# Dividing the low-digit one-hots of the degree histogram between the Vector and Scalar engines

A Trainium2 kernel in raw Bass, reviewed for correctness before it was run.

## The reference

~~~python
import numpy as np
import jax
import jax.numpy as jnp
def _softmax(x, axis=-1):
    return jax.nn.softmax(x, axis=axis)
def _gelu(x):
    return jax.nn.gelu(x, approximate=True)
def _silu(x):
    return jax.nn.silu(x)
def _sigmoid(x):
    return jax.nn.sigmoid(x)
def _layernorm(x, axis=-1, eps=1e-05):
    m = jnp.mean(x, axis=axis, keepdims=True)
    v = jnp.var(x, axis=axis, keepdims=True)
    return (x - m) / jnp.sqrt(v + eps)
def _scatter_add(tgt, idx, src, axis=0):
    return tgt.at[idx].add(src)
def _segment_sum(src, seg, n):
    return jax.ops.segment_sum(src, seg, n)
kernel_name = 'mk_gnn_resnorm_d2_gnn_r8_68098b'
def setup_inputs(seed: int=0):
    np.random.seed(seed)
    _w = jnp.asarray
    def _rec_inputs():
        import jax
        import jax.numpy as jnp
        _gk = jax.random.key(seed)
        x = -8.776e-05 + 1 * jax.random.normal(jax.random.fold_in(_gk, 1), (6250, 512), jnp.float32)
        src = jax.random.randint(jax.random.fold_in(_gk, 2), (100000,), 0, 6250, jnp.int32)
        dst = jnp.minimum((6250 * jax.random.uniform(jax.random.fold_in(_gk, 3), (100000,)) ** 2.0).astype(jnp.int32), 49999)
        _o = jnp.argsort(dst, stable=True)
        src = src[_o]
        dst = dst[_o]
        return (x, src, dst)
    x, src, dst = _rec_inputs()
    def _L0_gnn_setup():
        import jax, jax.numpy as jnp
        import numpy as np
        def _gcn_conv(x, edge_index, W, b):
            N = x.shape[0]
            loops = jnp.arange(N, dtype=edge_index.dtype)
            src = jnp.concatenate([edge_index[0], loops])
            dst = jnp.concatenate([edge_index[1], loops])
            deg = jax.ops.segment_sum(jnp.ones_like(dst, dtype=x.dtype), dst, num_segments=N)
            dinv = jnp.where(deg > 0, jax.lax.rsqrt(deg), 0.0)
            norm = dinv[src] * dinv[dst]
            xw = x @ W
            msgs = norm[:, None] * xw[src]
            out = jax.ops.segment_sum(msgs, dst, num_segments=N)
            return out + b
        key = jax.random.key(seed)
        ks = jax.random.split(key, 8)
        N, E = (1250, 20000)
        IN, OUT, TC = (512, 512, 256)
        x = jax.random.normal(ks[0], (N, IN), dtype=jnp.float32)
        t_emb = jax.random.normal(ks[1], (TC,), dtype=jnp.float32)
        edge_index = jax.random.randint(ks[2], (2, E), 0, N, dtype=jnp.int64)
        W = jax.random.normal(ks[3], (IN, OUT), dtype=jnp.float32) / np.sqrt(IN)
        b = jnp.zeros((OUT,), dtype=jnp.float32)
        Wt = jax.random.normal(ks[4], (TC, OUT), dtype=jnp.float32) / np.sqrt(TC)
        bt = jnp.zeros((OUT,), dtype=jnp.float32)
        return {'x': x, 't_emb': t_emb, 'edge_index': edge_index, 'W': W, 'b': b, 'Wt': Wt, 'bt': bt}
    _L0_gnn_all = _L0_gnn_setup()
    _L0_gnn_in = {k: v for k, v in _L0_gnn_all.items() if k in ('t_emb', 'W', 'b', 'Wt', 'bt')}
    del _L0_gnn_all
    def _L1_gnn_setup():
        import jax, jax.numpy as jnp
        import numpy as np
        N_NODES = 6250
        N_EDGES = 100000
        D_IN = 512
        D_OUT = 512
        def sage_conv(x, src, dst, Wl, Wr, b, num_nodes):
            msg = x[src]
            summed = jax.ops.segment_sum(msg, dst, num_segments=num_nodes)
            cnt = jax.ops.segment_sum(jnp.ones((src.shape[0],), dtype=x.dtype), dst, num_segments=num_nodes)
            mean = summed / jnp.maximum(cnt, 1.0)[:, None]
            return mean @ Wl.T + x @ Wr.T + b
        key = jax.random.key(seed)
        ks = jax.random.split(key, 8)
        s = 1.0 / np.sqrt(D_IN)
        x = jax.random.normal(ks[0], (N_NODES, D_IN), dtype=jnp.float32)
        edge_index = jax.random.randint(ks[1], (2, N_EDGES), 0, N_NODES, dtype=jnp.int64)
        Wl1 = jax.random.normal(ks[2], (D_OUT, D_IN), dtype=jnp.float32) * s
        Wr1 = jax.random.normal(ks[3], (D_OUT, D_IN), dtype=jnp.float32) * s
        b1 = jnp.zeros((D_OUT,), dtype=jnp.float32)
        Wl2 = jax.random.normal(ks[4], (D_IN, D_OUT), dtype=jnp.float32) * s
        Wr2 = jax.random.normal(ks[5], (D_IN, D_OUT), dtype=jnp.float32) * s
        b2 = jnp.zeros((D_IN,), dtype=jnp.float32)
        return {'x': x, 'edge_index': edge_index, 'Wl1': Wl1, 'Wr1': Wr1, 'b1': b1, 'Wl2': Wl2, 'Wr2': Wr2, 'b2': b2}
    _L1_gnn_all = _L1_gnn_setup()
    _L1_gnn_in = {k: v for k, v in _L1_gnn_all.items() if k in ('Wl1', 'Wr1', 'b1', 'Wl2', 'Wr2', 'b2')}
    del _L1_gnn_all
    return {'x': x, 'src': src, 'dst': dst, 'L0_gnn_t_emb': _L0_gnn_in['t_emb'], 'L0_gnn_W': _L0_gnn_in['W'], 'L0_gnn_b': _L0_gnn_in['b'], 'L0_gnn_Wt': _L0_gnn_in['Wt'], 'L0_gnn_bt': _L0_gnn_in['bt'], 'L1_gnn_Wl1': _L1_gnn_in['Wl1'], 'L1_gnn_Wr1': _L1_gnn_in['Wr1'], 'L1_gnn_b1': _L1_gnn_in['b1'], 'L1_gnn_Wl2': _L1_gnn_in['Wl2'], 'L1_gnn_Wr2': _L1_gnn_in['Wr2'], 'L1_gnn_b2': _L1_gnn_in['b2']}
def reference(x, src, dst, L0_gnn_t_emb, L0_gnn_W, L0_gnn_b, L0_gnn_Wt, L0_gnn_bt, L1_gnn_Wl1, L1_gnn_Wr1, L1_gnn_b1, L1_gnn_Wl2, L1_gnn_Wr2, L1_gnn_b2):
    import jax
    import jax.numpy as jnp
    def _L0_gnn_ref(x, t_emb, edge_index, W, b, Wt, bt):
        import jax, jax.numpy as jnp
        import numpy as np
        def _gcn_conv(x, edge_index, W, b):
            N = x.shape[0]
            loops = jnp.arange(N, dtype=edge_index.dtype)
            src = jnp.concatenate([edge_index[0], loops])
            dst = jnp.concatenate([edge_index[1], loops])
            deg = jax.ops.segment_sum(jnp.ones_like(dst, dtype=x.dtype), dst, num_segments=N)
            dinv = jnp.where(deg > 0, jax.lax.rsqrt(deg), 0.0)
            norm = dinv[src] * dinv[dst]
            xw = x @ W
            msgs = norm[:, None] * xw[src]
            out = jax.ops.segment_sum(msgs, dst, num_segments=N)
            return out + b
        h = _gcn_conv(x, edge_index, W, b)
        time_emb = t_emb @ Wt + bt
        return h + time_emb
    def _L1_gnn_ref(x, edge_index, Wl1, Wr1, b1, Wl2, Wr2, b2):
        import jax, jax.numpy as jnp
        import numpy as np
        N_NODES = 6250
        N_EDGES = 100000
        D_IN = 512
        D_OUT = 512
        def sage_conv(x, src, dst, Wl, Wr, b, num_nodes):
            msg = x[src]
            summed = jax.ops.segment_sum(msg, dst, num_segments=num_nodes)
            cnt = jax.ops.segment_sum(jnp.ones((src.shape[0],), dtype=x.dtype), dst, num_segments=num_nodes)
            mean = summed / jnp.maximum(cnt, 1.0)[:, None]
            return mean @ Wl.T + x @ Wr.T + b
        src, dst = (edge_index[0], edge_index[1])
        n = x.shape[0]
        h = sage_conv(x, src, dst, Wl1, Wr1, b1, n)
        h = jax.nn.relu(h)
        return sage_conv(h, src, dst, Wl2, Wr2, b2, n)
    edge_index = jnp.stack([src, dst])
    x = _layernorm(x + _L0_gnn_ref(x, L0_gnn_t_emb, edge_index, L0_gnn_W, L0_gnn_b, L0_gnn_Wt, L0_gnn_bt), axis=-1)
    x = _layernorm(x + _L1_gnn_ref(x, edge_index, L1_gnn_Wl1, L1_gnn_Wr1, L1_gnn_b1, L1_gnn_Wl2, L1_gnn_Wr2, L1_gnn_b2), axis=-1)
    return x
_drawn_inputs = setup_inputs
def setup_inputs(seed=0):
    import zlib
    import numpy as np
    out = dict(_drawn_inputs(seed))
    spreads = {'L0_gnn_b': (0.0, 0.1),
     'L0_gnn_bt': (0.0, 0.1),
     'L1_gnn_b1': (0.0, 0.1),
     'L1_gnn_b2': (0.0, 0.1)}
    factors = {}
    for name, (base, spread) in spreads.items():
        noise = np.random.default_rng([zlib.crc32(name.encode()), seed]).standard_normal(out[name].shape)
        drawn = base * np.exp(spread * noise) if base else spread * noise
        out[name] = jnp.asarray(drawn.astype(out[name].dtype))
    for name, factor in factors.items():
        out[name] = (out[name] * factor).astype(out[name].dtype)
    return out
~~~

## The kernel before

This version passed the check below.

Parts that the change does not touch are left out, as marked.

~~~python
import concourse.bass as bass
from concourse import mybir
from contextlib import ExitStack
def gnn_resnorm(nc, x, src, dst, t_emb, w0, b0, wt, bt, wl1t, wr1t, b1, wl2t, wr2t, b2, out):
    fp32, bf16 = mybir.dt.float32, mybir.dt.bfloat16
    i32, i16 = mybir.dt.int32, mybir.dt.int16
    ALU, ACT = mybir.AluOpType, mybir.ActivationFunctionType
    N, D = x.shape
    E = src.shape[0]
    P = 128
    T = -(-N // P)
    TAIL = N - (T - 1) * P
    KD = D // P
    KE = t_emb.shape[0] // P
    EPS = 1e-5
    H = P // 2
    WT = 2 * T
    WIN_BITS = 127
    assert WT + 1 <= WIN_BITS
    CH = 2
    GROUP = CH * P
    SLOTS = 8
    HR = 4
    FRONT = SLOTS * GROUP
    REAL = -(-(FRONT + E) // GROUP)
    NBLK = -(-REAL // SLOTS)
    NG = NBLK * SLOTS
    assert NBLK % 2 == 0
    STEP = 2 * FRONT
    NC = NG * CH
    QC = 8
    CQ = NC // QC
    NW = NG // HR
    assert NW < P
    SB = -(-NG // P)
    PR = 1
    SUMS = 2
    HID = 2
    LAG = 3
    FIN_AT, DEV_AT, NORM_AT = 3, 4, 6
    NL = 3
    EC = -(-E // P)
    CAP = 23
    NODE = 4
    DW = P // NODE
    KEYS = NODE * T
    CB = 4
    TX = T + 1
    WX = 2 * TX
    PAD = 20000
    MOST = FRONT + CAP * EC
    B0MAX = 2 * (MOST // STEP)
    CCOLS = -(-MOST // P) + CB
    CTILES = T + 3
    BATCH_BITS = 2 ** 11 - 1
    BLOCK_BITS = 255
    assert NL * NBLK <= BLOCK_BITS
    assert DW * (-(-CCOLS // CB) + 1) <= BATCH_BITS
    XL = 2 + -(-(T - 2) // 8)
    SORT_GAP, LOADS_GAP = 3600, 7600
    ROUNDS_PER_HALF, ROUNDS_PER_END = 4 / 3, 0.64
    assert MOST < 2 ** 15 and NW + 1 < P
    COUNT_BLOCKS = DW // 2
    BATCHES, AHEAD = 4, 2
    assert BATCHES == 2 * AHEAD
    DENSE_BLOCKS = -(-T // 2)
    OWN0 = 2 * DENSE_BLOCKS
    assert COUNT_BLOCKS + DENSE_BLOCKS + B0MAX < NBLK and OWN0 + 1 < CTILES
    GMAX = DW * (-(-CCOLS // CB) + 1)
    TWOS = [(t, min(2, T // 7 - t % (T // 7))) for t in range(T) if t % (T // 7) % 2 == 0]
    PAIRS = len(TWOS) // 7
    assert len(TWOS) == 7 * PAIRS
    HB = 34
    EPAD = NG * GROUP
    NB, BT = 7, T // 7
    assert EC % HB == 0 and NB * BT == T and EC // HB % 2 == 1
    assert CQ * QC == NC and CQ <= P and EPAD > FRONT + P * EC
    ctx = ExitStack()
    with ctx:
        def sb(name, shape, dt, scope=ctx):
            return scope.enter_context(nc.sbuf_tensor(name, shape, dt))
        def pb(name, shape, dt):
            return ctx.enter_context(nc.psum_tensor(name, shape, dt))
        def sem(name):
            return ctx.enter_context(nc.semaphore(name))
        src_rows = nc.dram_tensor("src_rows", [NG, GROUP], i32, kind="Internal").ap()
        dst_rows = nc.dram_tensor("dst_rows", [NG, GROUP], i32, kind="Internal").ap()
        table0 = nc.dram_tensor("table0", [T * P, D], fp32, kind="Internal").ap()
        rows32 = [nc.dram_tensor(f"rows32_{n}", [T * P, D], fp32, kind="Internal").ap() for n in range(1, NL)]
        tables = [table0] + rows32
        X = sb("X", [P, T, D], fp32)
        idx_tab = sb("idx_tab", [P, (NBLK + 2) * SLOTS * CH], i16)
        dst_tab = sb("dst_tab", [P, NC], i16)
        dst_end = sb("dst_end", [P, 2 * CH], fp32)
        win_base = sb("win_base", [P, WT + 2], fp32)
        ended = sb("ended", [1, 1 + NG], i32)
        halves = sb("halves", [1, 2 + NW], i32)
# ... lines 98 to 100 left out
        b_all = sb("b_all", [P, D], fp32)
        ones = sb("ones", [P, P], fp32)
        ident = sb("ident", [P, P], fp32)
        iota_row = sb("iota_row", [P, P], bf16)
        iota_key = sb("iota_key", [P, KEYS], bf16)
        zeros = sb("zeros", [P, P], bf16)
# ... lines 107 to 110 left out
        sqsum = sb("sqsum", [P, T], fp32)
        eps = sb("eps", [P, 1], fp32)
        unsorted = sb("unsorted", [1, 8], i32)
        start_blk = sb("start_blk", [1, 1], i32)
        counts = sb("counts", [P, CTILES, P], i16)
        cbuf = sb("cbuf", [P, P], fp32)
        lifted = sb("lifted", [P, 1], fp32)
        dense_first = sb("dense_first", [1, DW + 1], i32)
        dense_shift = sb("dense_shift", [1, DW + 1], i32)
        dense_seq = sb("dense_seq", [1, 2 * (DW + 1)], i32)
        key_base = sb("key_base", [P, DW + 1], fp32)
        idx_ring = sb("idx_ring", [P, 2 * SLOTS * CH], i32)
        early = ExitStack()
        dst_nat = sb("dst_nat", [P, EC], i32, early)
        dst_next = sb("dst_next", [P, EC], i32, early)
        late_ext = sb("late_ext", [P, EC], i32, early)
        dst_ext = sb("dst_ext", [P, EC], i32, early)
        dst_hi_i = sb("dst_hi_i", [P, EC], i32, early)
        dst_lo_i = sb("dst_lo_i", [P, EC], i32, early)
        dst_hi = sb("dst_hi", [P, EC], bf16, early)
        dst_lo = sb("dst_lo", [P, EC], bf16, early)
        iota_lo = sb("iota_lo", [P, P, HB], bf16, early)
        oh_lo = sb("oh_lo", [P, 2, P, HB], bf16, early)
        oh_hi = sb("oh_hi", [P, 2, TX, HB], bf16, early)
        falls = sb("falls", [P, EC], bf16, early)
        fall_sum = sb("fall_sum", [P, 1], fp32, early)
        hpad = sb("hpad", [1, EPAD - E - FRONT], i32, early)
        early.close()
        mid = ExitStack()
        dst_f = sb("dst_f", [P, NC], fp32, mid)
        ended_f = sb("ended_f", [P, SB * P], fp32, mid)
        assert 4 * NC <= 4 * SLOTS * CH * H
        stage = sb("stage", [P, 2, BT, D], fp32, mid)
        cnt = sb("cnt", [P, TX], fp32, mid)
        hist_rows = sb("hist_rows", [P, P], fp32, mid)
        deg = sb("deg", [P, T], fp32, mid)
        n_w = sb("n_w", [P, TX, 2], fp32, mid)
        end_w = sb("end_w", [P, WX], fp32, mid)
        grp_f = sb("grp_f", [P, 2, WX], fp32, mid)
        grp_i = sb("grp_i", [P, WT], i32, mid)
        grp_s = sb("grp_s", [P, WT], i32, mid)
        end_g = sb("end_g", [P, WT], fp32, mid)
        first_i = sb("first_i", [P, 2], i32, mid)
        first_f = sb("first_f", [P, 3], fp32, mid)
        iota_w = sb("iota_w", [P, WX], fp32, mid)
        iota_s = sb("iota_s", [P, SB], fp32, mid)
        pick = sb("pick", [P, SB + 2, WT], fp32, mid)
        ended_s = sb("ended_s", [P, SB], fp32, mid)
        ended_h = sb("ended_h", [P, 1], fp32, mid)
# ... lines 160 to 177 left out
        W = (W_left, W_right)
# ... lines 179 to 186 left out
        sort_tile = sb("sort_tile", [P, EC], fp32, sort)
        sort_skip = sb("sort_skip", [P, EC], fp32, sort)
        before = sb("before", [P, P], fp32, sort)
        not_before = sb("not_before", [P, P], fp32, sort)
# ... lines 191 to 196 left out
        loads = ExitStack()
        loads_gap = sb("loads_gap", [P, LOADS_GAP], fp32, loads)
        src_nat = sb("src_nat", [P, QC, P], i32, loads)
        drow_nat = sb("drow_nat", [P, QC, P], i32, loads)
# ... lines 201 to 203 left out
        src_f = sb("src_f", [P, QC, P], fp32, loads)
        drow_f = sb("drow_f", [P, QC, P], fp32, loads)
        loads.close()
        raw = sb("raw", [P, SLOTS, CH, D], fp32)
        columns = ExitStack()
        src_i = sb("src_i", [P, CCOLS], i32, columns)
        part_i = sb("part_i", [P, CCOLS], i32, columns)
        columns.close()
        sources = ExitStack()
        oh_src = sb("oh_src", [P, BATCHES * P, CB], bf16, sources)
        sources.close()
        hbuf = sb("hbuf", [P, HID, D], fp32)
        selfT = sb("selfT", [P, D], fp32)
        selfbuf = sb("selfbuf", [P, D], fp32)
        sum_ps = pb("sum_ps", [P, SUMS * D], fp32)
        aggT_ps = pb("aggT_ps", [P, D], fp32)
        selfT_ps = pb("selfT_ps", [P, D], fp32)
        prod_ps = pb("prod_ps", [P, PR * D], fp32)
        root_ps = pb("root_ps", [P, D], fp32)
        iota_ps = pb("iota_ps", [P, D], fp32)
        dense_ps = pb("dense_ps", [P, D], fp32)
        hist_ps = root_ps
        dense_rng_ps = dense_ps
        tmp_ps = [prod_ps, sum_ps[:, D:2 * D], iota_ps, sum_ps[:, 0:D]]
        names = """edges_copied pad_made dst_loaded x_loaded consts_made oh_ready oh_used hist_done hist_copied hist_turned deg_made
            total_ps rows_loaded rows_cast src_ps dst_ps tabs_made loads_done bias_ps b0_made b0_all_ps bias_made x_biased ended_made
            staged_act staged_dve stage_stored0 stage_stored1 wl_loaded wr_loaded chain oh_made
            self_loaded sum_ready half_taken agg_ready aggT_done aggT_ready prod_ready prod_read next_made next_used
            own_added selfT_done selfT_ready root_ready root_added root_taken
            mean_ready squares_made rstd_ready norm_ready x_stored h_stored h_ready x_reloaded idx_copied
            out_stored start_made ranges_ps ranges_made c_made c_used c_ready c_taken cbuf_ready dense_done last_sum ended_ps ended_copied base_ps rel_made b_loaded end_copied b2_added slot_claimed x_tail_zero""".split()
        names += """order_read order_ps order_known sort_loaded sort_consts sort_oh_made sort_ranked sort_placed
            sort_counted sort_scattered sort_taken sort_read sort_made sort_done""".split()
        S = {n: sem(n) for n in names}
        slot_full = [sem(f"slot_full{n}") for n in range(SLOTS)]
        slot_read = [sem(f"slot_read{n}") for n in range(SLOTS)]
        block = ctx.enter_context(nc.Block())
        X2 = X[:, :, :].rearrange("p t d -> p (t d)")
        def tile_of_x(t1):
            return X2[:, bass.ds(t1 * D - D, D)]
        def free_again(n, L, uses):
            return L * (n == SLOTS - 1) + 1 + uses
        def rows_of(t1):
            return bass.ds((t1 % T) * P, P)
        def counts_read(L):
            return (0, OWN0, OWN0 + T + 2)[L]
        def first_block(eng):
            eng.wait_ge(S["start_made"], 1)
            return eng.value_load(start_blk[0:1, 0:1], min_val=0, max_val=B0MAX)
        def each_block(eng, b0, L, part, step=1):
            begin = (NBLK - b0) * L
            with eng.Fori(begin & BLOCK_BITS, begin + (NBLK - b0), step) as i:
                part(i, nc.s_assert_within(i + (b0 - begin), 0, NBLK - 1,
                                           skip_runtime_bounds_check_because="the blocks from the first one on"))
# ... lines 258 to 304 left out
        def load_columns(eng, buf, skip):
            for p0, p1 in ((0, P // 16 * 14), (P // 16 * 14, P - 1)):
                eng.dma_start(buf[p0:p1, :], dst[p0 * EC + skip:p1 * EC + skip].rearrange("(p c) -> p c", c=EC)
                              ).then_inc(S["dst_loaded"], 16)
            left = E - (P - 1) * EC - skip
            eng.dma_start(buf[P - 1:P, 0:left], dst[E - left:E].rearrange("(a c) -> a c", a=1)
                          ).then_inc(S["dst_loaded"], 16)
            eng.wait_ge(S["pad_made"], 1)
            eng.dma_start(buf[P - 1:P, left:EC], hpad[0:1, 0:EC - left]).then_inc(S["dst_loaded"], 16)
        @block.sync
        def _(sp):
            load_columns(sp, dst_nat, 0)
            full = E // GROUP * GROUP
            for rows, edges in ((src_rows, src), (dst_rows, dst)):
                flat = rows.rearrange("g e -> (g e)")
                sp.dma_start(flat[FRONT:FRONT + full].rearrange("(g e) -> g e", e=GROUP),
                             edges[0:full].rearrange("(g e) -> g e", e=GROUP)).then_inc(S["edges_copied"], 16)
                sp.dma_start(flat[FRONT + full:FRONT + E].rearrange("(a e) -> a e", a=1),
                             edges[full:E].rearrange("(a e) -> a e", a=1)).then_inc(S["edges_copied"], 16)
                sp.dma_start(flat[FRONT + E:EPAD].rearrange("(a e) -> a e", a=1),
                             hpad[0:1, 0:EPAD - E - FRONT]).then_inc(S["edges_copied"], 16)
                sp.dma_start(flat[0:FRONT].rearrange("(a g e) -> a g e", a=1, e=GROUP),
                             hpad[0:1, 0:GROUP].unsqueeze(1).to_broadcast([1, SLOTS, GROUP])).then_inc(S["edges_copied"], 16)
            sp.wait_ge(S["x_tail_zero"], 1)
            sp.dma_start(X[0:TAIL, T - 2, :], x[(T - 1) * P:N, :]).then_inc(S["x_loaded"], 16)
            sp.dma_start(X[:, T - 1, :], x[0:P, :]).then_inc(S["x_loaded"], 16)
            for a in range(0, T - 2, 8):
                many = min(8, T - 2 - a)
                sp.dma_start(X[:, a:a + many, :],
                             x[(a + 1) * P:(a + 1 + many) * P, :].rearrange("(t p) d -> p t d", p=P)
                             ).then_inc(S["x_loaded"], 16)
            sp.wait_ge(S["edges_copied"], 8 * 16)
            sp.wait_ge(S["order_known"], 1)
            with sp.If(sp.value_load(unsorted[0:1, 0:1], min_val=0, max_val=EPAD) > 0):
                sp.wait_ge(S["hist_done"], 1)
                for rows, buf in ((src_rows, sort_src), (dst_rows, sort_dst)):
                    flat = rows.rearrange("g e -> (g e)")
                    sp.dma_start(buf[:, :],
                                 flat[FRONT:FRONT + P * EC].rearrange("(p c) -> p c", p=P)).then_inc(S["sort_loaded"], 16)
                sp.wait_ge(S["sort_done"], 2)
            sp.nop()
# ... lines 346 to 404 left out
        def _(pool):
            nc.gpsimd.memset(hpad[0:1, :], PAD).then_inc(S["pad_made"], 1)
            nc.gpsimd.memset(X[:, T - 2, :], 0.0).then_inc(S["x_tail_zero"], 1)
            nc.gpsimd.memset(lifted[:, :], float(T * P))
# ... lines 409 to 423 left out
            nc.gpsimd.iota(iota_row[:, :], [[1, P]], base=0, channel_multiplier=0,
                           allow_small_or_imprecise_dtypes=True).then_inc(S["consts_made"], 1)
            pool.wait_ge(S["consts_made"], 1)
            nc.gpsimd.affine_select(out=lifted[:, :], in_=lifted[:, :], compare_op=ALU.is_ge, fill=0.0, base=-CAP,
                                    pattern=[[0, 1]], channel_multiplier=1)
            nc.gpsimd.affine_select(out=ident[:, :], in_=ident[:, :], compare_op=ALU.not_equal, fill=1.0, base=0,
                                    pattern=[[-1, P]], channel_multiplier=1).then_inc(S["consts_made"], 1)
            pool.wait_ge(S["hist_done"], 1)
            nc.gpsimd.iota(key_base[:, :], [[KEYS, DW + 1]], base=-P * T, channel_multiplier=0,
                           allow_small_or_imprecise_dtypes=True)
# ... lines 434 to 437 left out
            nc.gpsimd.iota(iota_s[:, :], [[P, SB]], base=0, channel_multiplier=1,
                           allow_small_or_imprecise_dtypes=True).then_inc(S["consts_made"], 1)
            pool.wait_ge(S["order_known"], 1)
            with pool.If(pool.value_load(unsorted[0:1, 0:1], min_val=0, max_val=EPAD) > 0):
                pool.wait_ge(S["edges_copied"], 8 * 16)
                nc.gpsimd.affine_select(out=before[:, :], in_=ones[:, :], compare_op=ALU.is_gt, fill=0.0, base=0,
                                        pattern=[[1, P]], channel_multiplier=-1)
# ... lines 445 to 462 left out
            for L in range(NL):
# ... lines 464 to 470 left out
                def gather(i, half):
                    pool.wait_ge(S["idx_copied"], i + 1)
                    for n in range(SLOTS):
                        pool.wait_ge(slot_read[n], i + free_again(n, L, 0))
                        pool.sem_inc(S["slot_claimed"], 1)
                        for j in range(CH):
                            at = (half * SLOTS + n) * CH + j
                            nc.gpsimd.indirect_dma_start(
                                out=raw[:, n, j, :], out_offset=None, in_=tables[L][:, :],
                                in_offset=bass.IndirectOffsetOnAxis(ap=idx_ring[:, at:at + 1], axis=0),
                            ).then_inc(slot_full[n], 16)
                def two_blocks(i, b):
                    gather(i, 0)
                    gather(i + 1, 1)
                each_block(pool, b0, L, two_blocks, 2)
        @block.vector
        def _(dve):
            v = nc.vector
            count = [0]
            def link(ins):
                count[0] += 1
                ins.then_inc(S["chain"], 1)
                dve.wait_ge(S["chain"], count[0])
            dve.sem_inc(S["prod_read"], PR + LAG)
            dve.sem_inc(S["agg_ready"], 1)
            dve.sem_inc(S["root_added"], 1 + LAG)
            dve.sem_inc(S["x_biased"], LAG)
            dve.sem_inc(S["mean_ready"], LAG)
            dve.sem_inc(S["rstd_ready"], LAG)
            dve.wait_ge(S["dst_loaded"], 16 * 8)
            dve.wait_ge(S["consts_made"], 2)
            link(v.tensor_scalar(late_ext[:, :], dst_nat[:, :], float(P), lifted[:, 0:1], ALU.is_lt, ALU.mult))
            link(v.tensor_tensor(dst_ext[:, :], dst_nat[:, :], late_ext[:, :], ALU.add))
            v.scalar_tensor_tensor(falls[:, :], dst_ext[:, :], 0.0, dst_next[:, :], ALU.add, ALU.is_gt,
                                   accum_out=fall_sum[:, :]).then_inc(S["order_read"], 1)
            v.tensor_scalar(dst_hi_i[:, :], dst_ext[:, :], 7, None, ALU.arith_shift_right)
            link(v.tensor_scalar(dst_lo_i[:, :], dst_ext[:, :], P - 1, None, ALU.bitwise_and))
            v.tensor_copy(dst_hi[:, :], dst_hi_i[:, :])
            link(v.tensor_copy(dst_lo[:, :], dst_lo_i[:, :]))
            dve.wait_ge(S["consts_made"], 1)
            dve.wait_ge(S["order_ps"], 1)
            v.tensor_copy(unsorted[0:1, 0:1], aggT_ps[0:1, 0:1]).then_inc(S["order_known"], 1)
            def one_hots(b, half):
                dve.wait_ge(S["oh_used"], b + 1)
                lo_b = dst_lo[:, bass.ds(b * HB, HB)].unsqueeze(1).to_broadcast([P, P, HB])
                hi_b = dst_hi[:, bass.ds(b * HB, HB)].unsqueeze(1).to_broadcast([P, TX, HB])
                v.tensor_tensor(oh_lo[:, half, :, :], iota_lo[:, :, :], lo_b, ALU.is_equal)
                v.tensor_tensor(oh_hi[:, half, :, :], iota_lo[:, 0:TX, :], hi_b,
                                ALU.is_equal).then_inc(S["oh_ready"], 1)
            with dve.Fori(0, EC // HB - 1, 2) as b:
                one_hots(b, 0)
                one_hots(b + 1, 1)
            one_hots(EC // HB - 1, 0)
            dve.wait_ge(S["hist_done"], 1)
            dve.wait_ge(S["edges_copied"], 8 * 16)
            v.tensor_copy(hist_rows[0:TX, :], hist_ps[0:TX, 0:P]).then_inc(S["hist_copied"], 1)
            dve.wait_ge(S["hist_turned"], 1)
            v.tensor_copy(deg[:, 0:T - 1], selfT_ps[:, 1:T])
            link(v.tensor_copy(cnt[:, :], selfT_ps[:, 0:TX]))
            link(v.tensor_tensor(deg[:, T - 1:T], cnt[:, 0:1], cnt[:, T:TX], ALU.add))
            v.tensor_scalar(dinv[:, :], deg[:, :], 1.0, None, ALU.add).then_inc(S["deg_made"], 1)
            link(v.tensor_scalar(rcnt[:, :], deg[:, :], 1.0, None, ALU.max))
            link(v.reciprocal(rcnt[:, :], rcnt[:, :]))
            dve.wait_ge(S["deg_made"], 2)
            v.reciprocal(dinv[:, :], dinv[:, :]).then_inc(S["deg_made"], 1)
            def group_starts():
                dve.wait_ge(S["total_ps"], 1)
                v.tensor_copy(n_w[:, :, 0], tmp_ps[0][:, 0:TX])
                link(v.tensor_copy(n_w[:, :, 1], tmp_ps[1][:, 0:TX]))
                n_of = n_w[:, :, :].rearrange("p t h -> p (t h)")
                link(v.tensor_tensor_scan(end_w[:, :], ones[:, 0:WX], n_of, 0.0, ALU.mult, ALU.add))
                link(v.tensor_scalar(grp_f[:, 0, :], end_w[:, :], float(FRONT), None, ALU.add))
                v.tensor_scalar(grp_f[:, 1, :], grp_f[:, 0, :], -1.0, None, ALU.add)
                link(v.tensor_copy(first_i[:, 0:1], grp_f[:, 0, 1:2]))
                link(v.tensor_tensor(grp_f[:, 0, :], grp_f[:, 0, :], n_of, ALU.subtract))
                link(v.tensor_scalar(first_i[:, 1:2], first_i[:, 0:1], STEP.bit_length() - 1, None, ALU.arith_shift_right))
                v.tensor_scalar(start_blk[:, :], first_i[0:1, 1:2], 2.0, None, ALU.mult).then_inc(S["start_made"], 1)
                v.tensor_scalar(first_f[:, 0:1], first_i[:, 1:2], float(2 * SLOTS), None, ALU.mult)
                link(v.tensor_scalar(first_f[:, 1:2], first_i[:, 1:2], float(2 * SLOTS // HR), None, ALU.mult))
                dve.wait_ge(S["consts_made"], 3)
            def sort_edges():
                dve.wait_ge(S["order_known"], 1)
                with dve.If(dve.value_load(unsorted[0:1, 0:1], min_val=0, max_val=EPAD) > 0):
                    dve.wait_ge(S["sort_loaded"], 32)
                    dve.wait_ge(S["sort_consts"], 1)
                    v.tensor_scalar(sort_tile_i[:, :], sort_dst[:, :], float(P), lifted[:, 0:1], ALU.is_lt,
                                    ALU.mult).then_inc(S["sort_made"], 1)
                    dve.wait_ge(S["sort_made"], 1)
                    v.tensor_tensor(sort_dst[:, :], sort_dst[:, :], sort_tile_i[:, :], ALU.add).then_inc(S["sort_made"], 1)
# ... lines 560 to 565 left out
                    v.tensor_scalar(sort_skip[:, :], sort_tile[:, :], float(WX), float(2 * EPAD), ALU.is_ge,
                                    ALU.mult).then_inc(S["sort_done"], 1)
                    dve.wait_ge(S["sort_done"], 1)
                    with dve.Fori(0, EC) as c:
                        col = bass.ds(c, 1)
                        v.tensor_scalar(sort_oh[:, :], iota_w[:, :], sort_tile[:, col], None,
                                        ALU.is_equal).then_inc(S["sort_oh_made"], 1)
                        v.tensor_copy(edge_val[:, 0:1], sort_src[:, col])
                        v.tensor_copy(edge_val[:, 1:2], sort_dst[:, col])
# ... lines 575 to 617 left out
            def biases():
                dve.wait_ge(S["bias_ps"], 1)
                dve.wait_ge(S["consts_made"], 2)
                v.tensor_copy(bin_row[0:1, :], selfT_ps[0:1, :]).then_inc(S["b0_made"], 1)
            def tile_end_counts():
# ... lines 623 to 641 left out
            def ranges():
# ... lines 643 to 669 left out
                v.scalar_tensor_tensor(dense_shift[:, :], dense_f[0:1, 4, :], float(-CB), dense_f[0:1, 5, :], ALU.mult,
                                       ALU.add).then_inc(S["ranges_made"], 1)
            dve.wait_ge(S["deg_made"], 3)
            dve.wait_ge(S["x_loaded"], 16 * XL)
            for n, (first, many) in enumerate(TWOS):
                b = first // BT
                if b >= 2 and first % BT == 0:
                    dve.wait_ge((S["stage_stored0"], S["stage_stored1"])[b % 2], 16 * PAIRS * (b // 2))
                if many == 2:
                    t = first + 1
                    v.tensor_scalar(stage[:, b % 2, t % BT, :], X[:, t, :], dinv[:, t:t + 1], None,
                                    ALU.mult).then_inc(S["staged_dve"], 1)
                if n == 1:
                    group_starts()
# ... lines 684 to 708 left out
            def dense_batch(w, g, shift):
# ... lines 710 to 714 left out
                v.scalar_tensor_tensor(
                    oh_key[:, bass.ds((g & (BATCHES - 1)) * KEYS, KEYS), :], iota_key[:, :].unsqueeze(2).to_broadcast([P, KEYS, CB]),
                    key_base[:, bass.ds(w, 1)], key[:, bass.ds(c, CB)].unsqueeze(1).to_broadcast([P, KEYS, CB]),
                    ALU.add, ALU.is_equal).then_inc(S["c_made"], 1)
            def count_edges(i, half):
                w = i * 2 + half
# ... lines 721 to 744 left out
            def finish(L, t1):
# ... lines 746 to 758 left out
                v.tensor_scalar(column(sums, t1), column(sums, t1), -1.0 / D, None,
                                ALU.mult).then_inc(S["mean_ready"], 1)
            def add_halves(L, w1, h):
                if h == 0:
# ... lines 763 to 782 left out
            def norm(L, t1):
# ... lines 784 to 787 left out
                v.tensor_scalar(tile_of_x(t1), tile_of_x(t1), column(sums, t1), column(root, t1), ALU.add,
                                ALU.mult).then_inc(S["norm_ready"], 1)
            def targets_of_end(L, end, base, half):
                g = dve.value_load(end_at[0:1, bass.ds(end, 1)], min_val=0, max_val=REAL - 1)
# ... lines 792 to 799 left out
            for L in range(NL):
# ... lines 801 to 817 left out
                def half_block(which, cols, read, times):
                    dve.wait_ge(read, times)
                    v.tensor_tensor(
                        oh[:, which * HR:(which + 1) * HR, :, :].rearrange("p n j e -> p (n j) e"),
                        iota_ps[:, 0:H].unsqueeze(1).to_broadcast([P, HR * CH, H]),
                        dst_rel[:, cols].unsqueeze(2).to_broadcast([P, HR * CH, H]),
                        ALU.is_equal).then_inc(S["oh_made"], 1)
                def groups(i, b):
                    ends = halves_before(mybir.EngineType.DVE, b)
# ... lines 827 to 850 left out
                    dve.wait_ge(S["x_reloaded"], 16 * T)
                if L > 0:
                    dve.wait_ge(S["b_loaded"], 16 * L)
                each_block(dve, b0, L, groups)
                if L == 1:
                    finish(L, T - 1)
                    finish(L, T)
                else:
                    norm(L, T - 2)
                    finish(L, T - 1)
                    norm(L, T - 1)
                    finish(L, T)
                    norm(L, T)
        @block.scalar
        def _(act):
            a = nc.scalar
            act.sem_inc(S["h_stored"], 16 * (HID + LAG))
            act.sem_inc(S["aggT_ready"], LAG)
            act.sem_inc(S["c_taken"], 2)
            act.sem_inc(S["squares_made"], LAG)
            act.sem_inc(S["root_taken"], LAG)
            load_columns(act, dst_next, 1)
            act.wait_ge(S["consts_made"], 1)
            a.activation(sqsum[:, 0:1], eps[:, 0:1], ACT.Sqrt)
            act.wait_ge(S["deg_made"], 1)
            a.activation(dinv[:, :], dinv[:, :], ACT.Sqrt).then_inc(S["deg_made"], 1)
            act.wait_ge(S["deg_made"], 3)
            act.wait_ge(S["x_loaded"], 16 * XL)
            def edge_tables():
                act.wait_ge(S["src_ps"], 1)
                a.activation(idx_tab[:, 0:4 * CQ], tmp_ps[0][:, 0:4 * CQ], ACT.Copy)
                a.activation(idx_tab[:, 4 * CQ:NC], tmp_ps[1][:, 0:NC - 4 * CQ], ACT.Copy).then_inc(S["tabs_made"], 1)
                act.wait_ge(S["dst_ps"], 1)
                a.activation(dst_f[:, 0:4 * CQ], tmp_ps[2][:, 0:4 * CQ], ACT.Copy)
                a.activation(dst_f[:, 4 * CQ:NC], tmp_ps[3][:, 0:NC - 4 * CQ], ACT.Copy).then_inc(S["tabs_made"], 1)
            for n, (first, many) in enumerate(TWOS):
                b = first // BT
                if b >= 2 and first % BT == 0:
                    act.wait_ge((S["stage_stored0"], S["stage_stored1"])[b % 2], 16 * PAIRS * (b // 2))
                a.activation(stage[:, b % 2, first % BT, :], X[:, first, :], ACT.Copy,
                             scale=dinv[:, first:first + 1]).then_inc(S["staged_act"], 1)
                if n == 12:
                    edge_tables()
            act.wait_ge(S["tabs_made"], 1)
            b0 = first_block(act)
            a.activation(idx_tab[:, NC:NC + 2 * SLOTS * CH], idx_tab[:, bass.ds(b0 * (SLOTS * CH), 2 * SLOTS * CH)],
                         ACT.Copy).then_inc(S["tabs_made"], 1)
            act.wait_ge(S["tabs_made"], 3)
            def next_indices(to_half, of_block):
# ... lines 900 to 902 left out
            def next_counts(t1):
                a.activation(cbuf[:, :], counts[:, :, :].rearrange("p t n -> p (t n)")[:, bass.ds(t1 * P - P, P)], ACT.Copy,
                             scale=1.0).then_inc(S["cbuf_ready"], 1)
            for blk in range(2):
                next_indices(blk, b0 + blk)
# ... lines 908 to 954 left out
            def deviation(L, t1):
# ... lines 956 to 961 left out
                a.activation(column(root, t1), column(sqsum, t1), ACT.Sqrt, scale=1.0 / D,
                             bias=eps[:, 0:1]).then_inc(S["root_taken"], 1)
            def rectify(L, t1):
                act.wait_ge(S["prod_read"], t1 + (T * L + PR + LAG))
                act.wait_ge(S["h_stored"], t1 * 16 + 16 * LAG)
                a.activation(hidden(t1), tile_of_x(t1), ACT.Relu).then_inc(S["h_ready"], 1)
            for L in range(NL):
# ... lines 969 to 1003 left out
                if L == 1:
                    act.wait_ge(S["root_ready"], T + 1)
                    act.dma_start(W[1][:, :, :], wr2t.rearrange("(k p) d -> p k d", p=P)).then_inc(S["wr_loaded"], 16)
                    act.wait_ge(S["root_added"], T + 1 + LAG)
                    act.dma_start(b_all[:, :], b2.rearrange("(a d) -> a d", a=1).to_broadcast([P, D])
                                  ).then_inc(S["b_loaded"], 16)
                    act.wait_ge(S["h_stored"], 16 * (1 + HID + LAG))
# ... lines 1011 to 1020 left out
                        act.wait_ge(S["dense_done"], OWN0)
                        next_counts(1)
                        take_own(1)
            act.wait_ge(S["self_loaded"], 16 * own_loads(3))
        @block.tensor
        def _(pe):
            mm = nc.tensor.matmul
            def clear(bank, cols):
                return mm(bank[:, 0:cols], zeros[:, :], zeros[:, 0:1].to_broadcast([P, cols]), start=True, stop=False,
                          skip_group_check=True)
            pe.sem_inc(S["oh_used"], 2)
            pe.sem_inc(S["c_used"], BATCHES)
            pe.sem_inc(S["aggT_done"], 1)
            pe.sem_inc(S["root_ready"], 1)
            for n in range(SLOTS - 1):
                pe.sem_inc(slot_read[n], 1)
            pe.sem_inc(S["next_used"], 2)
            pe.sem_inc(S["prod_ready"], LAG)
            pe.wait_ge(S["consts_made"], 2)
            pe.wait_ge(S["order_read"], 1)
            mm(aggT_ps[0:1, 0:1], fall_sum[:, :], ones[:, 0:1], start=True, stop=True).then_inc(S["order_ps"], 1)
            clear(hist_ps, P)
            def count(b, half):
                pe.wait_ge(S["oh_ready"], b + 1)
                for c in range(HB):
                    last = mm(hist_ps[0:TX, 0:P], oh_hi[:, half, :, c], oh_lo[:, half, :, c], start=False, stop=False,
                              skip_group_check=True)
                last.then_inc(S["oh_used"], 1)
            with pe.Fori(0, EC // HB - 1, 2) as b:
                count(b, 0)
                count(b + 1, 1)
            count(EC // HB - 1, 0)
            mm(hist_ps[:, 0:P], zeros[:, :], zeros[:, 0:P], start=False, stop=True,
               skip_group_check=True).then_inc(S["hist_done"], 1)
            pe.wait_ge(S["hist_copied"], 1)
            nc.tensor.transpose(selfT_ps[:, 0:TX], hist_rows[0:TX, :], ident[0:TX, 0:TX]).then_inc(S["hist_turned"], 1)
            pe.wait_ge(S["deg_made"], 1)
            for h in range(2):
                total = mm(tmp_ps[h][:, 0:TX], ones[h * H:(h + 1) * H, :], cnt[h * H:(h + 1) * H, :], start=True, stop=True)
            total.then_inc(S["total_ps"], 1)
            pe.wait_ge(S["consts_made"], 3)
            mm(dense_rng_ps[0:1, 0:DW + 1], cnt[:, 0:1], node_mask[:, :], start=True, stop=True).then_inc(S["ranges_ps"], 1)
            pe.wait_ge(S["order_known"], 1)
            with pe.If(pe.value_load(unsorted[0:1, 0:1], min_val=0, max_val=EPAD) > 0):
                clear(aggT_ps, WX)
                with pe.Fori(0, EC) as c:
                    pe.wait_ge(S["sort_oh_made"], c + 1)
                    mm(aggT_ps[:, 0:WX], before[:, :], sort_oh[:, :], start=False, stop=True,
                       skip_group_check=True).then_inc(S["sort_ranked"], 1)
# ... lines 1070 to 1084 left out
            pe.wait_ge(S["ended_copied"], 1)
            mm(hist_ps[:, 0:SB * P], ones[0:1, :], ended_f[0:1, :], start=True, stop=True).then_inc(S["base_ps"], 1)
            pe.wait_ge(S["loads_done"], 16 * (3 + 2 * KE))
            for k in range(KE):
                mm(selfT_ps[0:2, :], tcol[:, k, :], late_wt[:, k, :], start=(k == 0), stop=False)
            mm(selfT_ps[0:2, :], ones[0:2, 0:2], bin_row[0:2, :], start=False, stop=True).then_inc(S["bias_ps"], 1)
            pe.wait_ge(S["b0_made"], 1)
            mm(selfT_ps[:, :], ones[0:1, :], bin_row[0:1, :], start=True, stop=True).then_inc(S["b0_all_ps"], 1)
            pe.wait_ge(S["tabs_made"], 2)
            b0 = first_block(pe)
# ... lines 1095 to 1236 left out
_INS = ['x', 'src', 'dst', 'L0_gnn_t_emb', 'L0_gnn_W', 'L0_gnn_b', 'L0_gnn_Wt', 'L0_gnn_bt', 'L1_gnn_Wl1', 'L1_gnn_Wr1',
        'L1_gnn_b1', 'L1_gnn_Wl2', 'L1_gnn_Wr2', 'L1_gnn_b2']
_TRANSPOSED = ('L1_gnn_Wl1', 'L1_gnn_Wr1', 'L1_gnn_Wl2', 'L1_gnn_Wr2')
def build(nc, arrays):
    args = [nc.dram_tensor(f"in_{n}", arrays[f"in_{n}"].shape, mybir.dt.from_np(arrays[f"in_{n}"].dtype),
                           kind="ExternalInput").ap() for n in _INS]
    out = nc.dram_tensor("out_0", arrays["in_x"].shape, mybir.dt.float32, kind="ExternalOutput").ap()
# ... lines 1244 to 1256 left out
~~~

## The change

The in-degree histogram multiplies one-hots of the high and low digits of each target, 34 columns a batch, and the Vector engine used to build all of them. The change hands the last nine low-digit columns of every batch to the otherwise idle Scalar engine, which forms |l - lo| with Abs and then relu(1 - |l - lo|), exactly 1 at the match and 0 elsewhere. The Vector engine prepares the negated digits once in `lo_neg` and keeps the other 25 columns. The tensor engine waits for both producers, and `LOADS_GAP` grows so that the early row loads stay clear of the two new buffers.

~~~diff
--- before.py
+++ after.py
@@ -56,9 +56,9 @@
     BLOCK_BITS = 255
     assert NL * NBLK <= BLOCK_BITS
     assert DW * (-(-CCOLS // CB) + 1) <= BATCH_BITS
     XL = 2 + -(-(T - 2) // 8)
-    SORT_GAP, LOADS_GAP = 3600, 7600
+    SORT_GAP, LOADS_GAP = 3600, 8360
     ROUNDS_PER_HALF, ROUNDS_PER_END = 4 / 3, 0.64
     assert MOST < 2 ** 15 and NW + 1 < P
     COUNT_BLOCKS = DW // 2
     BATCHES, AHEAD = 4, 2
@@ -69,9 +69,9 @@
     GMAX = DW * (-(-CCOLS // CB) + 1)
     TWOS = [(t, min(2, T // 7 - t % (T // 7))) for t in range(T) if t % (T // 7) % 2 == 0]
     PAIRS = len(TWOS) // 7
     assert len(TWOS) == 7 * PAIRS
-    HB = 34
+    HB, LO_ACT = 34, 9
     EPAD = NG * GROUP
     NB, BT = 7, T // 7
     assert EC % HB == 0 and NB * BT == T and EC // HB % 2 == 1
     assert CQ * QC == NC and CQ <= P and EPAD > FRONT + P * EC
@@ -131,8 +131,10 @@
         dst_lo = sb("dst_lo", [P, EC], bf16, early)
         iota_lo = sb("iota_lo", [P, P, HB], bf16, early)
         oh_lo = sb("oh_lo", [P, 2, P, HB], bf16, early)
         oh_hi = sb("oh_hi", [P, 2, TX, HB], bf16, early)
+        lo_neg = sb("lo_neg", [P, EC // HB, LO_ACT], fp32, early)
+        lo_off = sb("lo_off", [P, LO_ACT, P], bf16, early)
         falls = sb("falls", [P, EC], bf16, early)
         fall_sum = sb("fall_sum", [P, 1], fp32, early)
         hpad = sb("hpad", [1, EPAD - E - FRONT], i32, early)
         early.close()
@@ -224,9 +226,9 @@
         dense_ps = pb("dense_ps", [P, D], fp32)
         hist_ps = root_ps
         dense_rng_ps = dense_ps
         tmp_ps = [prod_ps, sum_ps[:, D:2 * D], iota_ps, sum_ps[:, 0:D]]
-        names = """edges_copied pad_made dst_loaded x_loaded consts_made oh_ready oh_used hist_done hist_copied hist_turned deg_made
+        names = """edges_copied pad_made dst_loaded x_loaded consts_made oh_ready oh_used lo_known lo_off_made lo_made hist_done hist_copied hist_turned deg_made
             total_ps rows_loaded rows_cast src_ps dst_ps tabs_made loads_done bias_ps b0_made b0_all_ps bias_made x_biased ended_made
             staged_act staged_dve stage_stored0 stage_stored1 wl_loaded wr_loaded chain oh_made
             self_loaded sum_ready half_taken agg_ready aggT_done aggT_ready prod_ready prod_read next_made next_used
             own_added selfT_done selfT_ready root_ready root_added root_taken
@@ -504,18 +506,20 @@
             v.scalar_tensor_tensor(falls[:, :], dst_ext[:, :], 0.0, dst_next[:, :], ALU.add, ALU.is_gt,
                                    accum_out=fall_sum[:, :]).then_inc(S["order_read"], 1)
             v.tensor_scalar(dst_hi_i[:, :], dst_ext[:, :], 7, None, ALU.arith_shift_right)
             link(v.tensor_scalar(dst_lo_i[:, :], dst_ext[:, :], P - 1, None, ALU.bitwise_and))
+            v.tensor_scalar(lo_neg[:, :, :], dst_lo_i[:, :].rearrange("p (b c) -> p b c", c=HB)[:, :, HB - LO_ACT:HB], -1.0, None,
+                            ALU.mult).then_inc(S["lo_known"], 1)
             v.tensor_copy(dst_hi[:, :], dst_hi_i[:, :])
             link(v.tensor_copy(dst_lo[:, :], dst_lo_i[:, :]))
             dve.wait_ge(S["consts_made"], 1)
             dve.wait_ge(S["order_ps"], 1)
             v.tensor_copy(unsorted[0:1, 0:1], aggT_ps[0:1, 0:1]).then_inc(S["order_known"], 1)
             def one_hots(b, half):
                 dve.wait_ge(S["oh_used"], b + 1)
-                lo_b = dst_lo[:, bass.ds(b * HB, HB)].unsqueeze(1).to_broadcast([P, P, HB])
+                lo_b = dst_lo[:, bass.ds(b * HB, HB - LO_ACT)].unsqueeze(1).to_broadcast([P, P, HB - LO_ACT])
                 hi_b = dst_hi[:, bass.ds(b * HB, HB)].unsqueeze(1).to_broadcast([P, TX, HB])
-                v.tensor_tensor(oh_lo[:, half, :, :], iota_lo[:, :, :], lo_b, ALU.is_equal)
+                v.tensor_tensor(oh_lo[:, half, :, 0:HB - LO_ACT], iota_lo[:, :, 0:HB - LO_ACT], lo_b, ALU.is_equal)
                 v.tensor_tensor(oh_hi[:, half, :, :], iota_lo[:, 0:TX, :], hi_b,
                                 ALU.is_equal).then_inc(S["oh_ready"], 1)
             with dve.Fori(0, EC // HB - 1, 2) as b:
                 one_hots(b, 0)
@@ -871,8 +875,22 @@
             act.sem_inc(S["root_taken"], LAG)
             load_columns(act, dst_next, 1)
             act.wait_ge(S["consts_made"], 1)
             a.activation(sqsum[:, 0:1], eps[:, 0:1], ACT.Sqrt)
+            act.wait_ge(S["lo_known"], 1)
+            def last_one_hots(b, half):
+                act.wait_ge(S["oh_used"], b + 1)
+                for c in range(LO_ACT):
+                    off = a.activation(lo_off[:, c, :], iota_row[:, :], ACT.Abs,
+                                       bias=lo_neg[:, bass.ds(b, 1), c:c + 1].rearrange("p b c -> p (b c)"))
+                off.then_inc(S["lo_off_made"], 1)
+                act.wait_ge(S["lo_off_made"], b + 1)
+                a.activation(oh_lo[:, half, :, HB - LO_ACT:HB].rearrange("p l c -> p c l"), lo_off[:, :, :], ACT.Relu,
+                             scale=-1.0, bias=ones[:, 0:1]).then_inc(S["lo_made"], 1)
+            with act.Fori(0, EC // HB - 1, 2) as b:
+                last_one_hots(b, 0)
+                last_one_hots(b + 1, 1)
+            last_one_hots(EC // HB - 1, 0)
             act.wait_ge(S["deg_made"], 1)
             a.activation(dinv[:, :], dinv[:, :], ACT.Sqrt).then_inc(S["deg_made"], 1)
             act.wait_ge(S["deg_made"], 3)
             act.wait_ge(S["x_loaded"], 16 * XL)
@@ -1041,8 +1059,9 @@
             mm(aggT_ps[0:1, 0:1], fall_sum[:, :], ones[:, 0:1], start=True, stop=True).then_inc(S["order_ps"], 1)
             clear(hist_ps, P)
             def count(b, half):
                 pe.wait_ge(S["oh_ready"], b + 1)
+                pe.wait_ge(S["lo_made"], b + 1)
                 for c in range(HB):
                     last = mm(hist_ps[0:TX, 0:P], oh_hi[:, half, :, c], oh_lo[:, half, :, c], start=False, stop=False,
                               skip_group_check=True)
                 last.then_inc(S["oh_used"], 1)
~~~

## The check

The check is the build for the chip, then a run in the instruction-level simulator with its race detector on. The run must end, and the outputs must be finite and agree with the reference within bounds. The ways it can end:

A. it passes
B. a data race: two accesses to the same memory (SBUF, PSUM or DRAM) that nothing orders, a PSUM bank conflict among them
C. a semaphore race: a wait that different increments can meet, or an increment or clear that is not ordered with a wait and can change what the wait sees
D. deadlock or hang: instructions wait on each other for ever, whether the build finds the cycle, the simulator stops, or the run times out
E. NaN or inf turns up in an output or on the way
F. wrong values: finite, but they differ from the reference by more than the check allows
G. a read of memory that was never written or still holds another tile's data, or an access out of bounds
H. the build refuses the kernel: no space, an operand or instruction that the hardware rules do not allow, or a check of the builder such as low-precision accumulation
I. the chip stops the program with an error

## The review, before the run

Sizes used: T=49, TX=50, EC=782, HB=34, so 23 batches. By sizes alone, early buffers run to byte 54808 of their region at the end of `oh_hi`. `lo_neg` adds 828 bytes and `lo_off` adds 2304, by sizes alone ending at 57940.

**SBUF overlay (least trust, with `lo_off` reuse).** The new buffers take 3132 bytes, but `LOADS_GAP` moves `src_nat` up by 760*4 = 3040. The new layout therefore needs about 100 bytes of slack that the old one had past `oh_hi`. Some sizes before `loads` are not shown. If `raw` starts at 24576 (an `oh` of 4096, two weights of 8192 and two rows of 2048, which is a guess), `src_nat` moves from 54976 to 58016, clear of 57940. `falls` and `hpad` already lay under the row buffers in that guess. Their uses end before `order_known`, except for the `hpad` copies counted by `edges_copied`. By rough sum the end of `loads` is near 212,000 bytes, below about 208 KiB. Moving `loads` up adds nothing above it.

**Later tenants of the new bytes.** The visible sort loads wait for `hist_done`, and so does the pool work. PE now waits `lo_made >= b + 1` in all 23 batches before that increment, so the last reads of `lo_neg` and `lo_off` are over.

**`oh_lo`, two writers.** DVE writes columns 0:25 and ACT writes 25:34, disjoint bytes in each 68-byte row. Both wait `oh_used >= b + 1`. With the initial 2, batch b needs counts 0..b-2 finished, which frees its half. PE waits for both `oh_ready` and `lo_made`. A detector that compared only bounding ranges would object, but a byte-exact one has nothing to report.

**`lo_off`, one buffer.** Read after write: `off.then_inc(S["lo_off_made"], 1)` sits on the ninth Abs, and ACT waits b+1 before the Relu. The next batch's Abs overwrites `lo_off` with no wait on the previous Relu, because `oh_used >= b + 2` proves only Relu(b-1). This is write after read on one engine. The Trainium skill (TensorE: Matmul & The Clock Gate) calls ACT strict FIFO, so the Relu's reads precede the later writes. It races only if the detector wants a semaphore even here.

**`lo_neg`.** `dst_lo_i` is linked before the multiply, and the multiply raises `lo_known`, on which ACT waits. Element [b, c] is -lo of column 34b+25+c, matching the column that PE reads.

**Counts.** `Fori(0, 22, 2)` plus one tail call gives 23 increments each of `lo_off_made` and `lo_made`. Each new semaphore has one incrementing engine. `oh_used` is still raised by PE alone.

**Deadlock.** ACT issues its four column loads before waiting for `lo_known`, so DVE's `16 * 8` can be met. DVE waits for `order_ps`, which PE raises before its first count. PE then waits for ACT, whose needs are `lo_known` and earlier counts. ACT's `deg_made` work comes after the histogram anyway. There is no cycle.

**Constants.** ACT has waited `consts_made >= 1`, raised by `iota_row`. `ones` is not set in the visible code. Pool's part before that iota is the only place left that serves PE's early read, and ACT already reads `eps` under the same wait.

**Numerics.** The Trainium skill (ScalarE: Activation LUTs) gives func(scale*in + bias). Digits and distances are integers up to 127, exact in bf16. Relu of 1-d is exactly 1 or 0. Padding 20000 has high digit 156, so its high one-hot row is zero. The skill also lists relu and abs as filler in every table set.

**Shapes and build.** The Relu has [P, 9, 128] on both sides; its output is a pure permutation. The bias is a run-time slice with two size-1 dimensions merged to [P, 1]. A strict `rearrange` could refuse strides 9 and 1, but counts of 1 should merge. The bias is fp32.

Chances: A 0.69, B 0.13, C 0.02, D 0.02, E 0.01, F 0.03, G 0.02, H 0.07, I 0.01.
Forecast: A

## The result

The version failed with a data race.

~~~text
RaceCondition: Single-core race (core 0)
WRITE(lo_off) without proper synchronization with prior op READ(lo_off) which is Activation instruction #15, but this WRITE is only synchronized with Activation instructions through #14.
Prior Instruction I-3273 : ACT Activation wait:S[lo_off_made]>=R[Activation_tmp_3206] out=[dt.bfloat16@oh_lo_set+25:[[8704, 128], [1, 9], [34, 128]]] in=[dt.bfloat16@lo_off_set:[[1152, 128], [1, 1152]], dt.float32@ones_set:[[128, 128], [1, 1]], -1, 0] func=ActivationFunctionType.Relu  update:S[lo_made]++1
Current Instruction I-3283 : ACT Activation out=[dt.bfloat16@lo_off_set:[[1152, 128], [1, 128]]] in=[dt.bfloat16@iota_row_set:[[128, 128], [1, 128]], dt.float32@lo_neg_set:R[Activation_tmp_3281][[207, 128], [1, 1]], 1, 0] func=ActivationFunctionType.Abs 
  F
~~~

## The repair

A later version passed the same check. Against the failing version:

~~~diff
--- before.py
+++ after.py
@@ -871,20 +871,22 @@
             act.sem_inc(S["h_stored"], 16 * (HID + LAG))
             act.sem_inc(S["aggT_ready"], LAG)
             act.sem_inc(S["c_taken"], 2)
             act.sem_inc(S["squares_made"], LAG)
             act.sem_inc(S["root_taken"], LAG)
             load_columns(act, dst_next, 1)
             act.wait_ge(S["consts_made"], 1)
             a.activation(sqsum[:, 0:1], eps[:, 0:1], ACT.Sqrt)
             act.wait_ge(S["lo_known"], 1)
+            act.sem_inc(S["lo_made"], 1)
             def last_one_hots(b, half):
                 act.wait_ge(S["oh_used"], b + 1)
+                act.wait_ge(S["lo_made"], b + 1)
                 for c in range(LO_ACT):
                     off = a.activation(lo_off[:, c, :], iota_row[:, :], ACT.Abs,
                                        bias=lo_neg[:, bass.ds(b, 1), c:c + 1].rearrange("p b c -> p (b c)"))
                 off.then_inc(S["lo_off_made"], 1)
                 act.wait_ge(S["lo_off_made"], b + 1)
                 a.activation(oh_lo[:, half, :, HB - LO_ACT:HB].rearrange("p l c -> p c l"), lo_off[:, :, :], ACT.Relu,
                              scale=-1.0, bias=ones[:, 0:1]).then_inc(S["lo_made"], 1)
             with act.Fori(0, EC // HB - 1, 2) as b:
                 last_one_hots(b, 0)
@@ -1054,19 +1056,19 @@
                 pe.sem_inc(slot_read[n], 1)
             pe.sem_inc(S["next_used"], 2)
             pe.sem_inc(S["prod_ready"], LAG)
             pe.wait_ge(S["consts_made"], 2)
             pe.wait_ge(S["order_read"], 1)
             mm(aggT_ps[0:1, 0:1], fall_sum[:, :], ones[:, 0:1], start=True, stop=True).then_inc(S["order_ps"], 1)
             clear(hist_ps, P)
             def count(b, half):
                 pe.wait_ge(S["oh_ready"], b + 1)
-                pe.wait_ge(S["lo_made"], b + 1)
+                pe.wait_ge(S["lo_made"], b + 2)
                 for c in range(HB):
                     last = mm(hist_ps[0:TX, 0:P], oh_hi[:, half, :, c], oh_lo[:, half, :, c], start=False, stop=False,
                               skip_group_check=True)
                 last.then_inc(S["oh_used"], 1)
             with pe.Fori(0, EC // HB - 1, 2) as b:
                 count(b, 0)
                 count(b + 1, 1)
             count(EC // HB - 1, 0)
             mm(hist_ps[:, 0:P], zeros[:, :], zeros[:, 0:P], start=False, stop=True,
~~~

## Which parts matter

Each of these was run through the same check:

- only the part of the repair at lines 880 to 882 (from `def last_one_hots(b, half):`) of the failing version: failed with a data race ("RaceCondition: Single-core race (core 0) / READ(oh_lo) without proper synchronization with prior op WRITE(oh_lo) which is Activation instruction #15, but this READ is only synchronized with Activation instructions through #0. / Prior Instruction I-3275 : ACT Activation wait:S[lo_off_made]>=R[Activation_tmp_3207] out=[dt.bfloat16@oh_lo_set+25:[[8704, 128], [1, 9], [34, 128]]] in=[dt.bfloat16@lo_off_set:[[1152, 128], [1, 1152]], dt.float32@ones_set:[[128, 128], [1, 1]], -1, 0] func=ActivationFunctionType.Relu  update:S[lo_made]++1")
- only the part of the repair at lines 1063 to 1063 (from `pe.wait_ge(S["lo_made"], b + 1)`) of the failing version: failed with a data race, as before

## Why

**The fault.** `lo_off` is one buffer, and every batch writes it and reads it on the Scalar engine. In `last_one_hots`, nine Abs activations fill `lo_off[:, c, :]`. The ninth raises `lo_off_made`, ACT runs `act.wait_ge(S["lo_off_made"], b + 1)`, and the Relu reads all of `lo_off[:, :, :]`. That wait orders the Relu after the writes. No wait orders the next batch's Abs after the Relu's read.

**How the message comes about.** The prior instruction is a Relu whose output is at `oh_lo_set+25`, so half 0, and whose wait takes its bound from a register, so it lies inside the `Fori`. The current instruction is an Abs that writes the first 128 elements of `lo_off`, so column c=0. It is the first Abs of the half-1 call that follows.

The numbers fit batch 0 if DMA starts are counted from 1. `load_columns` issues four, the Sqrt is #5, the nine Abs are #6 to #14 and the Relu is #15. The first partial run adds a `sem_inc` and a wait ahead of the Relu and it is still #15, which agrees with such operations not being counted. The convention itself is not printed.

Before its Abs, batch 1 has these proofs:

- `lo_off_made >= 1` has been waited for, which proves the Abs through #14.
- `oh_used >= 2` is met by `pe.sem_inc(S["oh_used"], 2)`, which proves nothing about ACT.

So the write is synchronized through #14 and the Relu is #15. In later batches `oh_used >= b + 2`, waited for by batch b+1, proves `count(b-1)` and therefore Relu(b-1), always one Relu short.

**The repair.** `act.wait_ge(S["lo_made"], b + 1)` before the Abs loop is the line that orders them. The Relu raises `lo_made`, so with the preset `act.sem_inc(S["lo_made"], 1)` the value b+1 means that Relu 0 to b-1 have finished. The preset lets batch 0 through. It also shifts the PE's count, so `pe.wait_ge(S["lo_made"], b + 1)` becomes `b + 2`. The last PE wait is 22+2=24, which equals 23 Relus plus the preset.

The runs of parts show that both hunks are needed:

- The ACT hunk alone fails with `READ(oh_lo)` against the Relu's write, synchronized "only ... through #0". The preset satisfies the PE's first wait before any Relu has run.
- The PE line alone fails with a data race "as before". Batch 1's Abs still has no wait that proves Relu 0; from batch 2 on, the stricter PE wait would prove the previous Relu through `oh_used`. The count would also fall short at the end, 24 wanted from 23 increments, but the race came first.

This is a real ordering by completion, so it cures the hazard as well as satisfying the checker. The gap size, the new buffers' places, the numerics and the `oh_lo` split are left as they were in the version that passes.

A smaller form would keep the PE line and have no preset: wait `lo_made >= b` before the Abs loop (not run). Double-buffering `lo_off` by half may also serve, since `oh_used` already proves the Relu two batches back (not run).

**Not settled.** The text of the second partial run is not printed, so which buffer it names is inferred.

## On a chip

Harm on a chip looks unlikely but is not shown by any run. The Trainium skill (ScalarE: Activation LUTs) has ACTIVATE stream one element per cycle per lane and back-to-back ones overlap by about 93 ns, roughly 112 elements; by the code the first Abs overwrites the 128 elements that the Relu read first of its 1152, so the overlap would fall on its tail. The repair replaces that timing argument with a guarantee.

## The review in hindsight

The review found the exact hazard and then talked itself out of it. It wrote that the next batch's Abs overwrites `lo_off` "with no wait on the previous Relu, because `oh_used >= b + 2` proves only Relu(b-1)", which is correct. The step that went wrong is letting "ACT strict FIFO, so the Relu's reads precede the later writes" settle the matter; its next sentence, "It races only if the detector wants a semaphore even here", named the right condition. It named the cause, gave B 0.13 and forecast A.

What it assumed unchecked is that the race detector accepts queue order on one engine. The printed code argued against that. The change itself puts `act.wait_ge(S["lo_off_made"], b + 1)` between two ACT instructions, so queue order was not relied on there, at least for a read after a write.

The passing kernel also guards the very same pattern, a read followed by a write on one engine. In `group_starts`, `link(v.tensor_copy(first_i[:, 0:1], grp_f[:, 0, 1:2]))` comes directly before the `tensor_tensor` that overwrites `grp_f[:, 0, :]`. That instruction does not read `first_i`, and its own inputs were linked earlier, so for that instruction the link serves the overwrite.

The overlay arithmetic that shared the "least trust" label with `lo_off` led to no failure.

## What to carry to other kernels

When a scratch buffer with a single slot is refilled in a loop, look for a wait in each direction: reader after writer, and next writer after reader. This check demanded the second here although both run on one in-order engine.
To test it, write down the highest instruction each wait proves complete just before the overwrite, counting increments preset before the loop as proof of nothing in the loop.
When a semaphore gets a preset so that an added wait lets the first trip through, shift every other wait on that semaphore by the same amount. The run with only the ACT half of that repair raced on a different buffer.
